# A change to a kernel

A Trainium2 kernel in raw Bass. Each change is traced through the code before it is run; then its result is given, and at the end why.

## The inputs

From the reference program:

~~~python
kernel_name = 'mk_flamingo_gated_d1_seqx_r4_f06d11'
~~~

The reference program's inputs, by name, type and shape:

~~~text
x: float32 [128, 128, 256]
ctx_768: float32 [128, 128, 192]
mask_BxS2_bf1: bool [128, 128]
g_xattn: float32 [1]
g_ffn: float32 [1]
L0_xattn_Wq: float32 [256, 256]
L0_xattn_Wk: float32 [192, 256]
L0_xattn_Wv: float32 [192, 256]
L0_xattn_Wo: float32 [256, 256]
L0_ffn_W1: float32 [1024, 256]
L0_ffn_b1: float32 [1024]
L0_ffn_W2: float32 [256, 1024]
L0_ffn_b2: float32 [256]
~~~

## The kernel

This version passes the check below. Parts that the changes do not touch are left out, as marked.

~~~python
from contextlib import ExitStack
import concourse.bass as bass
from concourse import mybir
F32 = mybir.dt.float32
F16 = mybir.dt.float16
BF16 = mybir.dt.bfloat16
I32 = mybir.dt.int32
U8 = mybir.dt.uint8
ACT = mybir.ActivationFunctionType
ALU = mybir.AluOpType
AX = mybir.AxisListType
HEADS = 16
EPS = 1e-5
NEWTON = 3
RSQRT_SEED = float(0x5F3759DF)
LN_PARTS = 5 + 3 * NEWTON
SEED_PARTS = 4
ROOT_PARTS = 2 + 4 * NEWTON
class Group:
    def __init__(self, half, parity):
        self.half, self.parity = half, parity
    def after(self, k):
        s = self.parity + k
        return Group(self.half + s // 2, s % 2)
    @property
    def n(self):
        return self.half * 2 + self.parity
    def batch(self, b):
        return self.half * 4 + (2 * self.parity + b)
def bass_gated_cross_attention_ternary_ffn(
    nc: bass.Bass, x, ctx_in, mask, g_xattn, g_ffn, wq, wk, wv, wo, w1, b1, w2, b2, out
):
    B, S, D = x.shape
    C = ctx_in.shape[2]
    FF = w1.shape[0]
    P = 128
    HD = D // HEADS
    KD = D // P
    CK = C // 2
    WS = 64.0
    T = 2 * S
    NG = B // 2
    UH = 4
    UNITS = HEADS // UH
    VW = 2 * (HD + 1)
    VH = HD + 1
    VC = 32
    SK = 64
    FB = FF // P
    QB = 4
    NQ = B // QB
    SCALE = float(HD) ** -0.5
    HR = 3 * HD
    SR = HR + 2
    RB = 64
    RK = 64
    MOVES = 5
    MAX_UNIT = 64.0
    LAG = 2
    HBUF = 4
    assert S == P and D == KD * P and CK <= P and C == 2 * CK and UH * S == 512 and B % 8 == 0 and FB % HBUF == 0
    x_v = x.rearrange("b s d -> s b d")
    out_v = out.rearrange("b s d -> s b d")
    ctx_v = ctx_in.rearrange("b s c -> s b c")
    with ExitStack() as top:
        def sem(name):
            return top.enter_context(nc.semaphore(name))
        def sb(name, shape, dt, where=top):
            return where.enter_context(nc.sbuf_tensor(name, shape, dt))
        xres = sb("xres", [P, B, D], F32)
        ident = sb("ident", [P, P], F32)
        ident16 = sb("ident16", [P, P], F16)
# ... lines 73 to 82 left out
        one = ExitStack()
        qk_rows = [None] * 2
        for p in range(2):
            qk_rows[p] = sb(f"qk_rows{p}", [P, 2, HEADS // KD, 2, KD, S], F16, one)
        wq16 = sb("wq16", [P, 2, KD, D], F16, one)
        wk16 = sb("wk16", [CK, 2, 2, D], F16, one)
# ... lines 89 to 98 left out
        QL, KH, QH, KL = range(4)
        qk16 = [sb(f"qk16_{p}", [P, 2, 4, KD, S], F16, one) for p in range(2)]
        v16_all = [sb(f"v16_{p}", [P, 2 * HEADS * VW + VC], F16, one) for p in range(2)]
        v16 = [v[:, 0:2 * HEADS * VW].rearrange("p (b h c) -> p b h c", b=2, h=HEADS) for v in v16_all]
        prob = [sb(f"prob{p}", [P, UH * S], F32, one) for p in range(UNITS)]
        wq_raw = prob[0][:].rearrange("p (k n) -> p k n", k=KD)
        wk_raw = prob[1][0:CK].rearrange("p (k n) -> p k n", k=2)
# ... lines 106 to 111 left out
        rsum = sb("rsum", [P, 2, HEADS], F32, one)
        attn = [sb(f"attn{p}", [P, HEADS, HD], F32, one) for p in range(2)]
        attnT16 = sb("attnT16", [P, 2, KD, T], F16, one)
        maskT = attn[0][:].rearrange("p h d -> p (h d)")[:, 0:P]
# ... lines 116 to 133 left out
        bank = [top.enter_context(nc.psum_tensor(f"bank{i}", [P, 512], F32)) for i in range(8)]
# ... lines 135 to 146 left out
        mask_counted = sem("mask_counted")
        mask_set = sem("mask_set")
        masks_picked, v_masked = sem("masks_picked"), sem("v_masked")
        gates_in = sem("gates_in")
        gates_set, gate_scaled = sem("gates_set"), sem("gate_scaled")
        x_in = sem("x_in")
        ctx_loaded = [sem(f"ctx_loaded{p}") for p in range(2)]
        ln_step = sem("ln_step")
        ln_ready, ln_done = sem("ln_ready"), sem("ln_done")
        seed_step, root_seeded, root_step = sem("seed_step"), sem("root_seeded"), sem("root_step")
        x_split, x_transposed, xT_copied = sem("x_split"), sem("x_transposed"), sem("xT_copied")
        ctx_split, ctx_transposed, ctxT_copied = sem("ctx_split"), sem("ctx_transposed"), sem("ctxT_copied")
        q_made, q_high, q_split = sem("q_made"), sem("q_high"), sem("q_split")
        k_made, k_high, k_split = sem("k_made"), sem("k_high"), sem("k_split")
        v_made, v_high, v_split = sem("v_made"), sem("v_high"), sem("v_split")
        qk_moved = [sem(f"qk_moved{b}") for b in range(2)]
        weights_high, weights_split = sem("weights_high"), sem("weights_split")
        rough_scored, max_taken = sem("rough_scored"), sem("max_taken")
        max_rounded, max_split = sem("max_rounded"), sem("max_split")
        max_transposed, maxT_copied = sem("max_transposed"), sem("maxT_copied")
        max_moved = [sem(f"max_moved{b}") for b in range(2)]
        scored, exp_done, prob_split = sem("scored"), sem("exp_done"), sem("prob_split")
        weighed, sums_taken, norm_done = sem("weighed"), sem("sums_taken"), sem("norm_done")
        attn_transposed, attnT_high, attnT_split = sem("attn_transposed"), sem("attnT_high"), sem("attnT_split")
        projected, x1_done = sem("projected"), sem("x1_done")
        ffn_in, b1_in, ffn_b2_in = sem("ffn_in"), sem("b1_in"), sem("ffn_b2_in")
        w_step, w_summed, w_ternary = sem("w_step"), sem("w_summed"), sem("w_ternary")
        w_transposed, wT_copied = sem("w_transposed"), sem("wT_copied")
        b2_scaled = sem("b2_scaled")
        y_step, y_ready, y_done = sem("y_step"), sem("y_ready"), sem("y_done")
        y_transposed, y_high, y_split = sem("y_transposed"), sem("y_high"), sem("y_split")
        biased = sem("biased")
        h_made, gelu_done, h_split = sem("h_made"), sem("gelu_done"), sem("h_split")
        h_used, y_added = sem("h_used"), sem("y_added")
        y_out = [sem(f"y_out{p}") for p in range(2)]
        NC_SETS = 3
        pj_halves = pj_bank[:].rearrange("p (b n) -> p b n", b=2)
        def halves_of(g, i):
            return qk16[g.parity][:, :, i].rearrange("p b m s -> p b (m s)")
        def rows_of(g, b, rows, i):
            return qk_rows[g.parity][rows, b, :, i].rearrange("d j m s -> d j (m s)")
        def move_q(sp, g, b, split, free):
            if free is not None:
                sp.wait_ge(scored, free)
            sp.wait_ge(q_split, split)
            sp.dma_start(rows_of(g, b, slice(0, HD), 0), qk16[g.parity][:, b, QH].rearrange("p m s -> p (m s)")
                         ).then_inc(qk_moved[b], 16)
        def move_k(sp, g, b, split):
            sp.wait_ge(k_split, split)
            sp.dma_start(rows_of(g, b, slice(0, HD), 1), qk16[g.parity][:, b, KH].rearrange("p m s -> p (m s)")
                         ).then_inc(qk_moved[b], 16)
            for r, i in ((HD, QL), (2 * HD, QH), (RB, KH)):
                sp.dma_start(qk_rows[g.parity][r:r + HD, b].rearrange("d j i m s -> d j (i m s)"),
                             qk16[g.parity][:, b, i:i + 2].rearrange("p i m s -> p (i m s)")).then_inc(qk_moved[b], 16)
        def move_max(sp, g, b, copied):
            sp.wait_ge(maxT_copied, copied)
            sp.dma_start(qk_rows[g.parity][HR:SR, b].rearrange("d j i m s -> d (j i m s)"), smaxT[b][:]).then_inc(max_moved[b], 16)
        def load_x(sp, half):
            sp.dma_start(xres[:, bass.ds(half * QB, QB), :], x_v[:, bass.ds(half * QB, QB), :]).then_inc(x_in, 16)
        def load_ctx(sp, g):
            sp.dma_start(ctx_sb[g.parity][:], ctx_v[:, bass.ds(g.batch(0), 2), :]).then_inc(
                ctx_loaded[g.parity], 16)
        def sp_group(sp, g, left):
            first = isinstance(g.half, int) and g.n == 0
            def held(value):
                return value if isinstance(value, int) else sp.snap(value)
            split1, split2 = held(g.n + 2), held(g.n + 3)
            scored_before = None if first else held(2 * UNITS * g.n)
            scored_b0 = held((g.n + 3) * (2 * UNITS) - 5 * UNITS)
            max_b1, max_b0 = held(g.batch(1) + 1), held(g.batch(0) + 3)
            x_past = held(g.half + 3) if g.parity == 0 else None
            if left >= 3:
                sp.wait_ge(ctx_transposed, split1)
                load_ctx(sp, g.after(3))
            if first:
                sp.wait_ge(rough_scored, UNITS + 1)
            if left >= 1:
                move_q(sp, g.after(1), 1, split1, scored_before)
                move_k(sp, g.after(1), 1, split1)
            move_max(sp, g, 1, max_b1)
            if left >= 2:
                move_q(sp, g.after(2), 0, split2, scored_b0)
            if g.parity == 0 and left >= 6:
                sp.wait_ge(ln_ready, x_past)
                load_x(sp, g.half + 3)
            if left >= 1:
                move_max(sp, g.after(1), 0, max_b0)
            if left >= 2:
                move_k(sp, g.after(2), 0, split2)
        def halves(x, part):
            return x.bitcast(F16)[:, (1, 0)[part]::2]
        def transpose_x(pe, g, tr_free):
            for busy in tr_free:
                pe.wait_ge(*busy)
            pe.wait_ge(x_split, g.n + 1)
            for part in range(2):
                for k in range(KD):
                    for b in range(2):
                        o = ((part * KD + k) * 2 + b) * S
                        last = pe.transpose(pv_bank[1][:].bitcast(F16)[:, o:o + S],
                                            halves(xln[:, b, k * P:(k + 1) * P], part), ident16[:])
            last.then_inc(x_transposed, 1)
            return [(xT_copied, g.n + 1)]
        def transpose_ctx(pe, g, tr_free):
            for busy in tr_free:
                pe.wait_ge(*busy)
            pe.wait_ge(ctx_split, g.n + 1)
            for part in range(2):
                for k in range(2):
                    for b in range(2):
                        o = ((part * 2 + k) * 2 + b) * S
                        last = pe.transpose(tr_bank[0:CK].bitcast(F16)[:, o:o + S],
                                            halves(ctx_sb[g.parity][:, b, k * CK:(k + 1) * CK], part), ident16[:])
            last.then_inc(ctx_transposed, 1)
            return [(ctxT_copied, g.n + 1)]
        SPLIT = ((0, 0), (0, 1), (1, 0))
        def by_batch(m):
            return pj_bank[:].rearrange("p (b m s) -> p m b s", m=KD, b=2)[:, m]
        def typed(x, part):
            return x.bitcast((BF16, F16)[part])
        def project_q(pe, g, m):
            if m == 0:
                pe.wait_ge(xT_copied, g.n + 1)
            for k in range(KD):
                for i, (wp, xp) in enumerate(SPLIT):
                    last = pe.matmul(by_batch(m), wq16[:, wp, k, m * P:(m + 1) * P],
                                     typed(xT16[:, xp, k, :], xp).rearrange("p (b s) -> p b s", b=2),
                                     start=(k == 0 and i == 0 and m == 0), stop=(k == KD - 1 and i == 2),
                                     skip_group_check=True)
            if m == KD - 1:
                last.then_inc(q_made, 1)
        def project_k(pe, g, m):
            if m == 0:
                pe.wait_ge(ctxT_copied, g.n + 1)
            for k in range(2):
                for i, (wp, xp) in enumerate(SPLIT):
                    last = pe.matmul(by_batch(m), wk16[:, wp, k, m * P:(m + 1) * P],
                                     typed(ctxT16[g.parity][:, xp, k, :], xp).rearrange("p (b s) -> p b s", b=2),
                                     start=(k == 0 and i == 0 and m == 0), stop=(k == 1 and i == 2),
                                     skip_group_check=True)
            if m == KD - 1:
                last.then_inc(k_made, 1)
        def project_v(pe, g, b):
            for k in range(2):
                for i, (wp, xp) in enumerate(SPLIT):
                    last = pe.matmul(pv_bank[0][:, b * D:(b + 1) * D],
                                     typed(ctxT16[g.parity][:, xp, k, b * S:(b + 1) * S], xp),
                                     wv16[:, wp, k, :], start=(k == 0 and i == 0 and b == 0),
                                     stop=(k == 1 and i == 2), skip_group_check=True)
            if b == 1:
                last.then_inc(v_made, 1)
        def rough_free(pe, g, b, u):
            n = g.batch(b) * UNITS + u
            if not (isinstance(n, int) and n < 2):
                pe.wait_ge(max_taken, n - 1)
            if u == 0:
                pe.wait_ge(qk_moved[b], 16 * MOVES * (g.n + 1))
        def rough_head(pe, g, b, u, c):
            q, k = (qk_rows[g.parity][RB:RB + RK, b, (u * UH + c) // KD, i, c % KD, :] for i in (1, 0))
            return pe.matmul(sm_bank[u % 2][:, c * S:(c + 1) * S], q, k, start=True, stop=True)
        def rough_scores(pe, g, b, u):
            rough_free(pe, g, b, u)
            for c in range(UH):
                last = rough_head(pe, g, b, u, c)
            last.then_inc(rough_scored, 1)
        max_bank = (pv_bank[1], tr_bank)
        def transpose_max(pe, g, b, tr_free):
            for busy in tr_free:
                pe.wait_ge(*busy)
            n = g.batch(b)
            pe.wait_ge(max_split, n + 1)
            pe.transpose(max_bank[b][:, 0:S // 2].bitcast(F16), smax16_all[:, b, :],
                         ident16[:]).then_inc(max_transposed, 1)
            return [(maxT_copied, n + 1)]
        def scores(pe, g, b, u, rough=None):
            n = g.batch(b) * UNITS + u
            if rough is not None:
                rough_free(pe, *rough)
            if u == 0:
                pe.wait_ge(max_moved[b], 16 * (g.n + 1))
            if not (isinstance(n, int) and n < 2):
                pe.wait_ge(exp_done, n - 1)
            for c in range(UH):
                if rough is not None:
                    made = rough_head(pe, *rough, c)
                    if c == UH - 1:
                        made.then_inc(rough_scored, 1)
                q, k = (qk_rows[g.parity][0:SK, b, (u * UH + c) // KD, i, c % KD, :] for i in (0, 1))
                last = pe.matmul(st_bank[u % 2][:, c * S:(c + 1) * S], k, q, start=True, stop=True)
            last.then_inc(scored, 1)
        def weigh(pe, g, b, u):
            n = g.batch(b)
            pe.wait_ge(prob_split, n * UNITS + (u + 1))
            if b == 0 and u == 0:
                pe.wait_ge(v_masked, g.n + 1)
# ... lines 342 to 344 left out
            for c in range(UH):
# ... lines 346 to 348 left out
                v_high = v16_all[g.parity][:, first + VH:first + VH + VC]
                high = prob[u][:].bitcast(BF16)[:, 2 * c * S + 1:2 * (c + 1) * S:2]
                low = prob[u][:].bitcast(F16)[:, 2 * c * S:2 * (c + 1) * S:2]
                pe.matmul(o, high, v_high, start=True, stop=False)
                pe.matmul(o, high, v_low, start=False, stop=False)
                last = pe.matmul(o, low, v_high, start=False, stop=True)
            last.then_inc(weighed, 1)
        def transpose_attn(pe, g, tr_free):
            for busy in tr_free:
                pe.wait_ge(*busy)
            pe.wait_ge(norm_done, 2 * (g.n + 1))
            for k in range(KD):
                for b in range(2):
                    last = pe.transpose(tr_bank[:, k * T + b * S:k * T + (b + 1) * S],
                                        attn[b][:].rearrange("p h d -> p (h d)")[:, k * P:(k + 1) * P], ident[:])
            last.then_inc(attn_transposed, 1)
            return [(attnT_split, g.n + 1)]
        def project_out(pe, g, tr_free):
            for busy in tr_free:
                pe.wait_ge(*busy)
            pe.wait_ge(attnT_split, g.n + 1)
            for b in range(2):
                for k in range(KD):
                    for i, (wp, xp) in enumerate(SPLIT):
                        last = pe.matmul(tr_bank[:, b * D:(b + 1) * D], attnT16[:, xp, k, b * S:(b + 1) * S],
                                         wo16[:, wp, k, :], start=(b == 0 and k == 0 and i == 0),
                                         stop=(k == KD - 1 and i == 2), skip_group_check=True)
            last.then_inc(projected, 1)
            return [(x1_done, g.n + 1)]
        def pe_first(pe):
# ... lines 379 to 382 left out
            pe.matmul(st_bank[1][:, 0:B], ones[:], vmask, start=True, stop=True).then_inc(mask_counted, 1)
            g0, g1, g2 = Group(0, 0), Group(0, 1), Group(1, 0)
            pe.wait_ge(ln_done, 2)
            pv = transpose_x(pe, g0, [])
# ... lines 387 to 411 left out
        def pe_group(pe, g, left):
# ... lines 413 to 422 left out
            if left >= 2:
                pe.wait_ge(k_split, g.n + 2)
                tr = transpose_ctx(pe, g2, tr)
                project_q(pe, g2, 0)
            scores(pe, g, 0, 1, (g1, 0, 0) if left >= 1 else None)
            if not first:
                weigh(pe, before, 1, 3)
            if left >= 2:
                project_q(pe, g2, 1)
            tr = transpose_max(pe, g, 1, tr)
            scores(pe, g, 0, 2, (g1, 0, 1) if left >= 1 else None)
            weigh(pe, g, 0, 0)
            if left >= 3:
                pv = transpose_x(pe, g3, pv)
            scores(pe, g, 0, 3, (g1, 0, 2) if left >= 1 else None)
            weigh(pe, g, 0, 1)
            if not first:
                tr = transpose_attn(pe, before, tr)
            if left >= 2:
                pe.wait_ge(q_split, g.n + 3)
                project_k(pe, g2, 0)
            scores(pe, g, 1, 0, (g1, 0, 3) if left >= 1 else None)
            weigh(pe, g, 0, 2)
            if left >= 2:
                project_k(pe, g2, 1)
            scores(pe, g, 1, 1, (g1, 1, 0) if left >= 1 else None)
            weigh(pe, g, 0, 3)
            if left >= 1:
                pv = transpose_max(pe, g1, 0, pv)
            scores(pe, g, 1, 2, (g1, 1, 1) if left >= 1 else None)
            if not first:
                tr = project_out(pe, before, tr)
            for busy in pv:
                pe.wait_ge(*busy)
            weigh(pe, g, 1, 0)
            scores(pe, g, 1, 3, (g1, 1, 2) if left >= 1 else None)
            weigh(pe, g, 1, 1)
            if left >= 1:
# ... lines 461 to 463 left out
            if left == 0:
                for u in range(2, UNITS):
                    weigh(pe, g, 1, u)
                tr = transpose_attn(pe, g, tr)
                project_out(pe, g, tr)
        def permuted(w, m):
            return w[:, m * P:(m + 1) * P].rearrange("p (d j) -> p d j", d=HD)
        def permuted_raw(raw, m):
            return raw.rearrange("p (j m d) -> p m d j", m=KD, d=HD)[:, m]
        def apply_x(act, g):
            act.wait_ge(ln_ready, g.half + 1)
            if not (isinstance(g.half, int) and g.n == 0):
                act.wait_ge(x_transposed, g.n)
            for b in range(2):
                r = 2 * g.parity + b
                act.activation(xln[:, b, :], row_of(g.batch(b)), ACT.Identity, bias=norm[:, 1, r:r + 1],
                               scale=norm[:, 0, r:r + 1]).then_inc(ln_done, 1)
        def copy_xT(act, g):
            act.wait_ge(x_transposed, g.n + 1)
            if not (isinstance(g.half, int) and g.n == 0):
                act.wait_ge(q_made, g.n)
            act.copy(xT16[:].rearrange("p i k t -> p (i k t)"), pv_bank[1][:].bitcast(F16)).then_inc(xT_copied, 1)
        def copy_ctxT(act, g):
            act.wait_ge(ctx_transposed, g.n + 1)
            if not (isinstance(g.half, int) and g.n < 2):
                act.wait_ge(v_made, g.n - 1)
            act.copy(ctxT16[g.parity][:].rearrange("p i k t -> p (i k t)"),
                     tr_bank[0:CK].bitcast(F16)).then_inc(ctxT_copied, 1)
        def high_q(act, g):
            act.wait_ge(q_made, g.n + 1)
            if not (isinstance(g.half, int) and g.n < 2):
                for b in range(2):
                    act.wait_ge(qk_moved[b], 16 * MOVES * (g.n - 1))
            act.activation(halves_of(g, QH), pj_halves, ACT.Identity, bias=0.0,
                           scale=1.0 / WS).then_inc(q_high, 1)
        def high_k(act, g):
            act.wait_ge(k_made, g.n + 1)
            act.activation(halves_of(g, KH), pj_halves, ACT.Identity, bias=0.0,
                           scale=1.0 / WS).then_inc(k_high, 1)
        def high_v(act, g):
            act.wait_ge(v_made, g.n + 1)
            if not (isinstance(g.half, int) and g.n < 2):
                act.wait_ge(weighed, 2 * UNITS * (g.n - 1))
            act.wait_ge(masks_picked, g.n + 1)
            for b in range(2):
                last = act.activation(v16[g.parity][:, b, :, VH:VH + HD],
                                      pv_bank[0][:, b * D:(b + 1) * D].rearrange("p (h d) -> p h d", h=HEADS),
                                      ACT.Identity, bias=0.0, scale=masks[g.parity][:, b:b + 1])
            last.then_inc(v_high, 1)
        def copy_maxT(act, g, b):
            n = g.batch(b)
            act.wait_ge(max_transposed, n + 1)
            if not (isinstance(g.half, int) and g.n == 0):
                act.wait_ge(max_moved[b], 16 * g.n)
            act.copy(smaxT[b][:],
                     max_bank[b][0:4 * HEADS, 0:S // 2].bitcast(F16)).then_inc(maxT_copied, 1)
        def exponentials(act, g, b, u):
            n = g.batch(b) * UNITS + u
            act.wait_ge(scored, n + 1)
            if not (isinstance(n, int) and n < UNITS):
                act.wait_ge(weighed, n - (UNITS - 1))
            act.activation(prob[u][:], st_bank[u % 2][:], ACT.Exp, bias=0.0,
                           scale=masks[g.parity][:, 2 + b:3 + b]).then_inc(exp_done, 1)
        def copy_attnT(act, g):
            act.wait_ge(attn_transposed, g.n + 1)
            if not (isinstance(g.half, int) and g.n == 0):
                act.wait_ge(projected, g.n)
            act.copy(attnT16[:, 0].rearrange("p k t -> p (k t)"), tr_bank[:]).then_inc(attnT_high, 1)
        def high_weights(act):
            act.wait_ge(weights_in, 16 * 4)
            for i, (raw, w) in enumerate(((wq_raw, wq16), (wk_raw, wk16), (wv_raw, wv16), (wo_raw, wo16))):
                for k in range(2):
                    if i >= 2:
                        last = act.activation(w[:, 0, k, :], raw[:, k, :], ACT.Identity, bias=0.0, scale=WS)
                        continue
                    for m in range(KD):
                        last = act.activation(permuted(w[:, 0, k], m), permuted_raw(raw[:, k], m), ACT.Identity,
                                              bias=0.0, scale=WS)
                last.then_inc(weights_high, 1)
        def act_first(act):
            g0, g1 = Group(0, 0), Group(0, 1)
            apply_x(act, g0)
            act.wait_ge(gates_in, 32)
# ... lines 547 to 556 left out
            copy_ctxT(act, g1)
            apply_x(act, g0.after(2))
            high_q(act, g1)
            copy_xT(act, g0.after(2))
            copy_maxT(act, g0, 0)
            high_k(act, g1)
            apply_x(act, g0.after(3))
        def act_group(act, g, left):
            first = isinstance(g.half, int) and g.n == 0
            g1, g2, g3 = g.after(1), g.after(2), g.after(3)
            before, g4 = g.after(-1), g.after(4)
            exponentials(act, g, 0, 0)
# ... lines 569 to 622 left out
        def row_of(batch):
            return xres[:, bass.ds(batch, 1), :].rearrange("p o d -> p (o d)")
        def norm_x(dve, half, parts):
            for i in parts:
                if i == 0:
                    dve.wait_ge(x_in, 16 * (half + 1))
                if i == LN_PARTS - 2 and not (isinstance(half, int) and half == 0):
                    dve.wait_ge(ln_done, QB * half)
                rows = [row_of(half * QB + b) for b in range(QB)] if i == 0 else ()
                ln_part(dve, i, rows, ln_step, half * (LN_PARTS - 1), ln_ready)
# ... lines 633 to 679 left out
        def low_x(pool, g):
            pool.wait_ge(ln_done, 2 * (g.n + 1))
            x = xln[:].rearrange("p b d -> p (b d)")
            pool.tensor_tensor(x.bitcast(F16)[:, 0::2], x, x.bitcast(BF16)[:, 1::2], ALU.subtract).then_inc(x_split, 1)
        def low_ctx(pool, g):
            pool.wait_ge(ctx_loaded[g.parity], 16 * (g.half + 1))
            x = ctx_sb[g.parity][:].rearrange("p b c -> p (b c)")
            pool.tensor_tensor(x.bitcast(F16)[:, 0::2], x, x.bitcast(BF16)[:, 1::2], ALU.subtract).then_inc(ctx_split, 1)
        def low_attn(dve, g):
            dve.wait_ge(attnT_high, g.n + 1)
            dve.tensor_tensor(attnT16[:, 1].rearrange("p k t -> p (k t)"), tr_bank[:],
                              attnT16[:, 0].rearrange("p k t -> p (k t)"), ALU.subtract).then_inc(attnT_split, 1)
        def low_q(dve, g):
            dve.wait_ge(q_high, g.n + 1)
            dve.scalar_tensor_tensor(halves_of(g, QL), pj_halves, 1.0 / WS,
                                     halves_of(g, QH), ALU.mult,
                                     ALU.subtract).then_inc(q_split, 1)
        def low_k(dve, g):
            dve.wait_ge(k_high, g.n + 1)
            dve.scalar_tensor_tensor(halves_of(g, KL), pj_halves, 1.0 / WS,
                                     halves_of(g, KH), ALU.mult,
                                     ALU.subtract).then_inc(k_split, 1)
        def low_weights(dve):
            for i, (raw, w) in enumerate(((wq_raw, wq16), (wk_raw, wk16), (wv_raw, wv16), (wo_raw, wo16))):
                dve.wait_ge(weights_high, i + 1)
                for k in range(2):
                    if i >= 2:
                        last = dve.scalar_tensor_tensor(w[:, 1, k, :], raw[:, k, :], WS, w[:, 0, k, :], ALU.mult,
                                                        ALU.subtract)
                        continue
                    for m in range(KD):
                        last = dve.scalar_tensor_tensor(permuted(w[:, 1, k], m), permuted_raw(raw[:, k], m), WS,
                                                        permuted(w[:, 0, k], m), ALU.mult, ALU.subtract)
                last.then_inc(weights_split, 1)
        def pick_masks(pool, g):
            if not (isinstance(g.half, int) and g.n < 2):
                pool.wait_ge(weighed, 2 * UNITS * (g.n - 1))
            pool.tensor_tensor(masks[g.parity][:].rearrange("p (i b) -> p i b", i=2),
                               ve[:, :, bass.ds(g.batch(0), 2)],
                               ones[:, 0:4].rearrange("p (i b) -> p i b", i=2), ALU.mult).then_inc(masks_picked, 1)
            pool.wait_ge(masks_picked, g.n + 1)
            pool.tensor_tensor(v16[g.parity][:, :, :, VH + HD], vone[:].unsqueeze(1).to_broadcast([P, 2, HEADS]),
                               masks[g.parity][:, 0:2].unsqueeze(2).to_broadcast([P, 2, HEADS]),
                               ALU.mult).then_inc(v_masked, 1)
        def low_v(dve, g):
            dve.wait_ge(v_high, g.n + 1)
            for b in range(2):
                last = dve.scalar_tensor_tensor(
                    v16[g.parity][:, b, :, 0:HD],
                    pv_bank[0][:, b * D:(b + 1) * D].rearrange("p (h d) -> p h d", h=HEADS),
                    masks[g.parity][:, b:b + 1], v16[g.parity][:, b, :, VH:VH + HD], ALU.mult, ALU.subtract)
            last.then_inc(v_split, 1)
        def take_max(dve, g, b, u):
            n = g.batch(b) * UNITS + u
            dve.wait_ge(rough_scored, n + 1)
            dve.tensor_reduce(smax[:, b, u * UH:(u + 1) * UH],
                              sm_bank[u % 2][:].rearrange("p (h j) -> p h j", h=UH), AX.X,
                              ALU.max).then_inc(max_taken, 1)
        def round_max(dve, g, b):
            n = g.batch(b)
            dve.wait_ge(max_taken, (n + 1) * UNITS)
            dve.tensor_scalar(smax16[:, b, 0, :, 0], smax[:, b, :].rearrange("p (j m) -> p j m", m=KD), 1.0 / MAX_UNIT, None,
                              ALU.mult).then_inc(max_rounded, 1)
        def low_max(dve, g, b):
            n = g.batch(b)
            dve.wait_ge(max_rounded, n + 1)
            dve.scalar_tensor_tensor(smax16[:, b, 1, :, 0], smax[:, b, :].rearrange("p (j m) -> p j m", m=KD),
                                     1.0 / MAX_UNIT, smax16[:, b, 0, :, 0], ALU.mult, ALU.subtract).then_inc(max_split, 1)
        def sum_weighed(dve, g, b):
            n = g.batch(b)
            dve.wait_ge(weighed, (n + 1) * UNITS)
            pv = pv_bank[b][:].rearrange("p (h c) -> p h c", h=HEADS)
            dve.reciprocal(rsum[:, b, :], pv[:, :, HD]).then_inc(sums_taken, 1)
        def normalise(dve, g, b):
            dve.wait_ge(sums_taken, g.batch(b) + 1)
            if not (isinstance(g.half, int) and g.n == 0):
                dve.wait_ge(attn_transposed, g.n)
            pv = pv_bank[b][:].rearrange("p (h c) -> p h c", h=HEADS)
            dve.tensor_tensor(attn[b][:], pv[:, :, 0:HD], rsum[:, b, :].unsqueeze(2).to_broadcast([P, HEADS, HD]),
                              ALU.mult).then_inc(norm_done, 1)
        def add_attention(dve, g):
            dve.wait_ge(projected, g.n + 1)
            if isinstance(g.half, int) and g.n == 0:
                dve.wait_ge(gate_scaled, 1)
            rows = xres[:, bass.ds(g.batch(0), 2), :]
            dve.scalar_tensor_tensor(rows, tr_bank[:].rearrange("p (b d) -> p b d", b=2), gate_xw, rows, ALU.mult,
                                     ALU.add).then_inc(x1_done, 1)
        def dve_first(dve):
# ... lines 768 to 770 left out
            for p in range(2):
                dve.memset(qk_rows[p][32:64, :, :, 0].rearrange("p b j m s -> p (b j) (m s)"), 0.0).then_inc(pads_set, 1)
                dve.memset(v16_all[p][:], 0.0).then_inc(pads_set, 1)
            dve.wait_ge(mask_in, 16)
# ... lines 775 to 787 left out
            dve.wait_ge(gates_set, 1)
            dve.tensor_scalar(gates[:, 0:1], gates[:, 2:3], 1.0 / WS, None, ALU.mult).then_inc(gate_scaled, 1)
            low_k(dve, g0)
            norm_x(dve, 1, range(0, LN_PARTS - 2))
# ... lines 792 to 809 left out
            def norm(i):
                if left == 0:
                    norm_y(dve, Group(0, 0), (i,))
                if g.parity == 1 and left >= 6 and i < SEED_PARTS:
                    seed_x(dve, g.half + 3, i)
# ... lines 815 to 871 left out
        def low_prob(pool, g, b, u):
            n = g.batch(b) * UNITS + u
            pool.wait_ge(exp_done, n + 1)
            pool.tensor_tensor(prob[u][:].bitcast(F16)[:, 0::2], prob[u][:], prob[u][:].bitcast(BF16)[:, 1::2],
                               ALU.subtract).then_inc(prob_split, 1)
# ... lines 877 to 893 left out
        def over_pairs(engine, do, pairs, apart=1):
            for s in range(2):
                do(engine, Group(0, s), 2 * pairs - 1 - s)
            with engine.Fori(1, pairs - apart) as i:
                for s in range(2):
                    do(engine, Group(i, s), 2 * apart + 1 - s)
            for r in range(pairs - apart, pairs):
                for s in range(2):
                    do(engine, Group(r, s), 2 * (pairs - r) - 1 - s)
        def over_groups(engine, do, apart=1):
            over_pairs(engine, do, NG // 2, apart)
        def steps(engine, do):
            over_pairs(engine, do, NQ // 2)
        def sum_weights(dve, i):
            dve.wait_ge(ffn_in, 16 * 2)
            dve.tensor_reduce(wstat[:, i:i + 1], (w1_raw, w2_raw)[i][:].rearrange("p a b -> p (a b)"), AX.X,
                              ALU.add, apply_absolute_value=True).then_inc(w_step, 1)
        def thresholds(dve):
            dve.wait_ge(w_summed, 1)
            dve.tensor_scalar(wstat[:, 2:4], h_bank[0][:, 0:2], 0.5 / float(FF * D), 0.5e-8, ALU.mult,
                              ALU.max).then_inc(w_step, 1)
            dve.wait_ge(w_step, 3)
            dve.tensor_scalar(wstat[:, 4:6], wstat[:, 2:4], -1.0, None, ALU.mult).then_inc(w_step, 1)
            dve.wait_ge(w_step, 4)
        def make_ternary(dve, i):
            raw, tern = ((w1_raw, w1_t), (w2_raw, w2_t))[i]
            flat = raw[:].rearrange("p a b -> p (a b)")
            if i:
                dve.wait_ge(w_ternary, i)
            dve.tensor_scalar(w_neg[:], flat, wstat[:, 4 + i:5 + i], None, ALU.is_lt).then_inc(w_step, 1)
            dve.wait_ge(w_step, 5 + i)
            dve.scalar_tensor_tensor(tern[:].rearrange("p a b -> p (a b)"), flat, wstat[:, 2 + i:3 + i],
                                     w_neg[:], ALU.is_gt, ALU.subtract).then_inc(w_ternary, 1)
        def scale_b2(dve):
            dve.wait_ge(ffn_b2_in, 16)
            dve.tensor_scalar(b2g[:], b2_sb[:], gate_f, None, ALU.mult).then_inc(b2_scaled, 1)
        def prepare_weights_pe(pe):
            pe.wait_ge(w_step, 2)
# ... lines 932 to 950 left out
        def prepare_weights_act(act):
            flat = [w1T[:, k, :] for k in range(KD)] + [
                w2T[:, 4 * q:4 * q + 4, :].rearrange("p f d -> p (f d)") for q in range(FB // 4)]
            for q, dst in enumerate(flat):
                act.wait_ge(w_transposed, q + 1)
                act.copy(dst, y_bank[0][q % 2][:].bitcast(F16)).then_inc(wT_copied, 1)
                if q == 1:
                    act.wait_ge(b1_in, 16)
                    for f in range(LAG):
                        gelu(act, Group(0, 0), f)
        def norm_y(dve, g, parts):
            for i in parts:
                if i == LN_PARTS - 2:
                    if isinstance(g.half, int) and g.n == 0:
                        dve.wait_ge(ln_done, B)
                    else:
                        dve.wait_ge(y_done, QB * g.n)
                rows = [row_of(g.n * QB + b) for b in range(QB)] if i == 0 else ()
                ln_part(dve, i, rows, y_step, g.n * (LN_PARTS - 1), y_ready)
        def apply_y(act, g, batches):
            act.wait_ge(y_ready, g.n + 1)
            if not (isinstance(g.half, int) and g.n == 0):
                act.wait_ge(y_transposed, KD * g.n)
            for b in batches:
                act.activation(yln[:, b, :], row_of(g.n * QB + b), ACT.Identity, bias=norm[:, 1, b:b + 1],
                               scale=norm[:, 0, b:b + 1]).then_inc(y_done, 1)
        def transpose_y(pe, g):
            pe.wait_ge(y_done, QB * (g.n + 1))
            for k in range(KD):
                if not (isinstance(g.half, int) and g.n == 0):
                    pe.wait_ge(y_split, KD * g.n)
                for b in range(QB):
                    last = pe.transpose(yt_bank[k][:, b * S:(b + 1) * S], yln[:, b, k * P:(k + 1) * P], ident[:])
                last.then_inc(y_transposed, 1)
        def high_y(act, g):
            for k in range(KD):
                act.wait_ge(y_transposed, KD * g.n + (k + 1))
                if k == 0 and not (isinstance(g.half, int) and g.n < 2):
                    act.wait_ge(h_made, FB * (g.n - 1))
                act.copy(y16[g.parity][:, 0, k, :], yt_bank[k][:]).then_inc(y_high, 1)
        def low_y(dve, g):
            for k in range(KD):
                dve.wait_ge(y_high, KD * g.n + (k + 1))
                dve.tensor_tensor(y16[g.parity][:, 1, k, :], yt_bank[k][:], y16[g.parity][:, 0, k, :],
                                  ALU.subtract).then_inc(y_split, 1)
# ... lines 996 to 1008 left out
        def gelu(act, g, f):
            n = g.n * FB + f
            act.wait_ge(h_made, n + 1)
            if not (isinstance(n, int) and n < HBUF):
                act.wait_ge(h_used, n - (HBUF - 1))
            act.activation(hid[f % HBUF][:], h_bank[f % 2][:], ACT.Gelu, bias=b1_sb[:, f:f + 1]).then_inc(gelu_done, 1)
        def low_h(dve, g, f):
            n = g.n * FB + f
            dve.wait_ge(gelu_done, n + 1)
            dve.tensor_tensor(hidl[f % HBUF][:], hid[f % HBUF][:], hid[f % HBUF][:].bitcast(BF16)[:, 1::2],
                              ALU.subtract).then_inc(h_split, 1)
        def second(pe, g, f):
            n = g.n * FB + f
            if f == 0 and not (isinstance(g.half, int) and g.n < 2):
                pe.wait_ge(y_added, QB * (g.n - 1))
            pe.wait_ge(h_split, n + 1)
            for b in range(QB):
                o = y_bank[g.parity][b // 2][:, (b % 2) * D:(b % 2 + 1) * D]
                high = hid[f % HBUF][:].bitcast(BF16)[:, 2 * b * S + 1:2 * (b + 1) * S:2]
                pe.matmul(o, high, w2T[:, f, :], start=(f == 0 and b % 2 == 0), stop=False, skip_group_check=True)
                last = pe.matmul(o, hidl[f % HBUF][:, b * S:(b + 1) * S], w2T[:, f, :], start=False,
                                 stop=(f == FB - 1), skip_group_check=True)
            last.then_inc(h_used, 1)
        def pe_step(pe, g, left):
            first = isinstance(g.half, int) and g.n == 0
            for f in range(FB):
# ... lines 1035 to 1040 left out
                elif not first:
                    second(pe, g.after(-1), FB - LAG + f)
                if f == FB - 2 and left >= 1:
                    transpose_y(pe, g.after(1))
            if left == 0:
                for f in range(FB - LAG, FB):
                    second(pe, g, f)
        def act_step(act, g, left):
            first = isinstance(g.half, int) and g.n == 0
            for f in range(FB):
                if not (first and f < LAG):
                    gelu(act, g, f)
                if f in (4, 5) and left >= 1:
                    apply_y(act, g.after(1), range((f - 4) * QB // 2, (f - 3) * QB // 2))
                if f == FB - 2 and left >= 1:
                    high_y(act, g.after(1))
        def add_y(dve, g, batches):
            dve.wait_ge(h_used, FB * (g.n + 1))
            dve.wait_ge(biased, g.n + 1)
            if not (isinstance(g.half, int) and g.n < 2):
                dve.wait_ge(y_out[g.parity], 16 * g.half)
            for b in batches:
                o = y_bank[g.parity][b // 2][:, (b % 2) * D:(b % 2 + 1) * D]
                dve.scalar_tensor_tensor(ystage[g.parity][:, b, :], o, gate_f,
                                         xres[:, bass.ds(g.n * QB + b, 1), :].rearrange("p o d -> p (o d)"),
                                         ALU.mult, ALU.add).then_inc(y_added, 1)
        def dve_step(dve, g, left):
            first = isinstance(g.half, int) and g.n == 0
            for f in range(FB):
                low_h(dve, g, f)
                if f < 4 and left >= 1:
                    norm_y(dve, g.after(1), (range(0, 2), range(2, 6), range(6, 10), range(10, LN_PARTS))[f])
                if f in (4, 5) and not first:
                    add_y(dve, g.after(-1), range((f - 4) * QB // 2, (f - 3) * QB // 2))
                if f == FB - 2 and left >= 1:
                    low_y(dve, g.after(1))
            if left == 0:
                add_y(dve, g, range(QB))
        def pool_step(pool, g, left):
            pool.wait_ge(y_done, QB * (g.n + 1))
            rows = xres[:, bass.ds(g.n * QB, QB), :]
            pool.tensor_tensor(rows, rows, b2g[:].unsqueeze(1).to_broadcast([P, QB, D]), ALU.add).then_inc(biased, 1)
        def sp_step(sp, g, left):
            sp.wait_ge(y_added, QB * (g.n + 1))
            sp.dma_start(out_v[:, bass.ds(g.n * QB, QB), :], ystage[g.parity][:]).then_inc(y_out[g.parity], 16)
        block = top.enter_context(nc.Block())
        @block.sync
        def _(sp):
            sp.dma_start(escale.bitcast(U8)[:, 0:S], mask).then_inc(mask_in, 16)
            load_x(sp, 0)
            load_ctx(sp, Group(0, 0))
            sp.dma_start(wq_raw, wq.rearrange("(k p) n -> p k n", p=P)).then_inc(weights_in, 16)
            sp.dma_start(wk_raw, wk.rearrange("(k p) n -> p k n", p=CK)).then_inc(weights_in, 16)
            sp.dma_start(wv_raw, wv.rearrange("(k p) n -> p k n", p=CK)).then_inc(weights_in, 16)
            sp.dma_start(wo_raw, wo.rearrange("(k p) n -> p k n", p=P)).then_inc(weights_in, 16)
            load_ctx(sp, Group(0, 1))
            sp.dma_start(gates[:, 0:1], g_xattn.partition_broadcast(P)).then_inc(gates_in, 16)
            sp.dma_start(gates[:, 1:2], g_ffn.partition_broadcast(P)).then_inc(gates_in, 16)
            sp.wait_ge(ln_ready, 1)
            load_x(sp, 1)
            sp.wait_ge(ctx_transposed, 1)
            load_ctx(sp, Group(1, 0))
            sp.wait_ge(pads_set, 4)
            sp.wait_ge(k_rows_set, 2)
            for b in range(2):
                move_q(sp, Group(0, 0), b, 1, None)
                move_k(sp, Group(0, 0), b, 1)
            sp.wait_ge(ln_ready, 2)
            load_x(sp, 2)
            sp.wait_ge(rough_scored, 1)
            move_max(sp, Group(0, 0), 0, 1)
            sp.wait_ge(k_rows_set, 4)
            move_q(sp, Group(0, 1), 0, 2, None)
            move_k(sp, Group(0, 1), 0, 2)
            over_groups(sp, sp_group, 3)
            sp.wait_ge(scored, 2 * UNITS * (NG - 1))
            sp.dma_start(w1_raw[:], w1.rearrange("(f p) d -> p f d", p=P)).then_inc(ffn_in, 16)
            sp.dma_start(w2_raw[:], w2.rearrange("(k p) f -> p k f", p=P)).then_inc(ffn_in, 16)
            sp.wait_ge(x1_done, NG)
            with nc.allow_non_contiguous_dma(reason="1024 biases, one a row"):
                sp.dma_start(b1_sb[:], b1.rearrange("(f p) -> p f", p=P)).then_inc(b1_in, 16)
            sp.dma_start(b2_sb[:], b2.partition_broadcast(P)).then_inc(ffn_b2_in, 16)
            steps(sp, sp_step)
            for p in range(2):
                sp.wait_ge(y_out[p], 16 * (NQ // 2))
        @block.gpsimd
        def _(pool):
            pool.memset(minus1[:], -1.0)
            pool.memset(one5[:], 1.5).then_inc(root_step, 1)
# ... lines 1130 to 1136 left out
            def clear_rows(p):
                pool.memset(qk_rows[p][RB:P].rearrange("p b j i m s -> p (b j i m s)"), 0.0).then_inc(k_rows_set, 1)
                pool.memset(qk_rows[p][32:64, :, :, 1].rearrange("p b j m s -> p (b j) (m s)"),
                            -MAX_UNIT).then_inc(k_rows_set, 1)
            low_ctx(pool, Group(0, 0))
            pool.wait_ge(ctx_split, 1)
            clear_rows(0)
            pool.wait_ge(k_rows_set, 2)
            low_x(pool, Group(0, 0))
            low_ctx(pool, Group(0, 1))
            pool.wait_ge(x_split, 1)
            pool.wait_ge(ctx_split, 2)
# ... lines 1149 to 1151 left out
            pool.wait_ge(mask_set, 1)
            pick_masks(pool, Group(0, 0))
            low_x(pool, Group(0, 1))
            low_ctx(pool, Group(1, 0))
            low_x(pool, Group(1, 0))
            for i in range(8):
                root_x(pool, 2, i)
# ... lines 1159 to 1162 left out
        def _(pe):
            pe_first(pe)
            over_groups(pe, pe_group, 2)
            prepare_weights_pe(pe)
            steps(pe, pe_step)
        @block.scalar
        def _(act):
            act_first(act)
            over_groups(act, act_group, 2)
            act.wait_ge(x1_done, NG)
            apply_y(act, Group(0, 0), range(QB))
            high_y(act, Group(0, 0))
            prepare_weights_act(act)
            steps(act, act_step)
        @block.vector
        def _(dve):
            dve_first(dve)
            over_groups(dve, dve_group, 3)
            dve.wait_ge(x1_done, NG)
            thresholds(dve)
            make_ternary(dve, 0)
            low_y(dve, Group(0, 0))
            make_ternary(dve, 1)
            scale_b2(dve)
            steps(dve, dve_step)
_INS = ["x", "ctx_768", "mask_BxS2_bf1", "g_xattn", "g_ffn", "L0_xattn_Wq", "L0_xattn_Wk", "L0_xattn_Wv",
        "L0_xattn_Wo", "L0_ffn_W1", "L0_ffn_b1", "L0_ffn_W2", "L0_ffn_b2"]
_OUTS = [((128, 128, 256), "float32")]
def kernel(**inputs):
# ... lines 1192 to 1197 left out
    for name in _INS:
        a = _np.ascontiguousarray(inputs[name])
        arrays[f"in_{name}_dram"] = a
        args.append(nc.dram_tensor(f"in_{name}_dram", a.shape, _mybir.dt.from_np(a.dtype), kind="ExternalInput").ap())
    for i, (shape, dtype) in enumerate(_OUTS):
        dt = _mybir.dt.from_np(_np.dtype(dtype))
        args.append(nc.dram_tensor(f"out_{i}_dram", shape, dt, kind="ExternalOutput").ap())
# ... lines 1205 to 1209 left out
~~~

## The check

Each version is built for the chip and then run in the instruction-level simulator with its race detector on. The run must end, and the outputs must be finite and agree with the reference within bounds. A version can fail by a data race, a semaphore race, a deadlock, NaN or inf, wrong values, a read of memory that it has not written, or a refusal by the build. The simulator fills memory that was never written with NaN and refuses most reads of bytes that still belong to an earlier tile.

## Change 1, to the kernel above

~~~diff
--- before.py
+++ after.py
@@ -54,7 +54,7 @@
     SR = HR + 2
     RB = 64
     RK = 64
-    MOVES = 5
+    MOVES = 4
     MAX_UNIT = 64.0
     LAG = 2
     HBUF = 4
@@ -159,7 +159,8 @@
         q_made, q_high, q_split = sem("q_made"), sem("q_high"), sem("q_split")
         k_made, k_high, k_split = sem("k_made"), sem("k_high"), sem("k_split")
         v_made, v_high, v_split = sem("v_made"), sem("v_high"), sem("v_split")
-        qk_moved = [sem(f"qk_moved{b}") for b in range(2)]
+        rough_moved = [[sem(f"rough_moved{p}{b}") for b in range(2)] for p in range(2)]
+        qk_moved = [[sem(f"qk_moved{p}{b}") for b in range(2)] for p in range(2)]
         weights_high, weights_split = sem("weights_high"), sem("weights_split")
         rough_scored, max_taken = sem("rough_scored"), sem("max_taken")
         max_rounded, max_split = sem("max_rounded"), sem("max_split")
@@ -185,19 +186,22 @@
             return qk16[g.parity][:, :, i].rearrange("p b m s -> p b (m s)")
         def rows_of(g, b, rows, i):
             return qk_rows[g.parity][rows, b, :, i].rearrange("d j m s -> d j (m s)")
-        def move_q(sp, g, b, split, free):
+        def move_rough(sp, g, b, high):
+            sp.wait_ge(q_high, high)
+            sp.wait_ge(k_high, high)
+            sp.dma_start(qk_rows[g.parity][RB:RB + HD, b].rearrange("d j i m s -> d j (i m s)"),
+                         qk16[g.parity][:, b, KH:QH + 1].rearrange("p i m s -> p (i m s)")).then_inc(rough_moved[g.parity][b], 16)
+        def move_qk(sp, g, b, split, free):
             if free is not None:
                 sp.wait_ge(scored, free)
             sp.wait_ge(q_split, split)
-            sp.dma_start(rows_of(g, b, slice(0, HD), 0), qk16[g.parity][:, b, QH].rearrange("p m s -> p (m s)")
-                         ).then_inc(qk_moved[b], 16)
-        def move_k(sp, g, b, split):
             sp.wait_ge(k_split, split)
-            sp.dma_start(rows_of(g, b, slice(0, HD), 1), qk16[g.parity][:, b, KH].rearrange("p m s -> p (m s)")
-                         ).then_inc(qk_moved[b], 16)
-            for r, i in ((HD, QL), (2 * HD, QH), (RB, KH)):
+            for i, half in ((0, QH), (1, KH)):
+                sp.dma_start(rows_of(g, b, slice(0, HD), i), qk16[g.parity][:, b, half].rearrange("p m s -> p (m s)")
+                             ).then_inc(qk_moved[g.parity][b], 16)
+            for r, i in ((HD, QL), (2 * HD, QH)):
                 sp.dma_start(qk_rows[g.parity][r:r + HD, b].rearrange("d j i m s -> d j (i m s)"),
-                             qk16[g.parity][:, b, i:i + 2].rearrange("p i m s -> p (i m s)")).then_inc(qk_moved[b], 16)
+                             qk16[g.parity][:, b, i:i + 2].rearrange("p i m s -> p (i m s)")).then_inc(qk_moved[g.parity][b], 16)
         def move_max(sp, g, b, copied):
             sp.wait_ge(maxT_copied, copied)
             sp.dma_start(qk_rows[g.parity][HR:SR, b].rearrange("d j i m s -> d (j i m s)"), smaxT[b][:]).then_inc(max_moved[b], 16)
@@ -220,19 +224,19 @@
                 load_ctx(sp, g.after(3))
             if first:
                 sp.wait_ge(rough_scored, UNITS + 1)
+            move_max(sp, g, 1, max_b1)
             if left >= 1:
-                move_q(sp, g.after(1), 1, split1, scored_before)
-                move_k(sp, g.after(1), 1, split1)
-            move_max(sp, g, 1, max_b1)
+                move_qk(sp, g.after(1), 1, split1, scored_before)
             if left >= 2:
-                move_q(sp, g.after(2), 0, split2, scored_b0)
+                for b in range(2):
+                    move_rough(sp, g.after(2), b, split2)
             if g.parity == 0 and left >= 6:
                 sp.wait_ge(ln_ready, x_past)
                 load_x(sp, g.half + 3)
             if left >= 1:
                 move_max(sp, g.after(1), 0, max_b0)
             if left >= 2:
-                move_k(sp, g.after(2), 0, split2)
+                move_qk(sp, g.after(2), 0, split2, scored_b0)
         def halves(x, part):
             return x.bitcast(F16)[:, (1, 0)[part]::2]
         def transpose_x(pe, g, tr_free):
@@ -300,7 +304,7 @@
             if not (isinstance(n, int) and n < 2):
                 pe.wait_ge(max_taken, n - 1)
             if u == 0:
-                pe.wait_ge(qk_moved[b], 16 * MOVES * (g.n + 1))
+                pe.wait_ge(rough_moved[g.parity][b], 16 * (g.half + 1))
         def rough_head(pe, g, b, u, c):
             q, k = (qk_rows[g.parity][RB:RB + RK, b, (u * UH + c) // KD, i, c % KD, :] for i in (1, 0))
             return pe.matmul(sm_bank[u % 2][:, c * S:(c + 1) * S], q, k, start=True, stop=True)
@@ -323,6 +327,7 @@
             if rough is not None:
                 rough_free(pe, *rough)
             if u == 0:
+                pe.wait_ge(qk_moved[g.parity][b], 16 * MOVES * (g.half + 1))
                 pe.wait_ge(max_moved[b], 16 * (g.n + 1))
             if not (isinstance(n, int) and n < 2):
                 pe.wait_ge(exp_done, n - 1)
@@ -493,7 +498,8 @@
             act.wait_ge(q_made, g.n + 1)
             if not (isinstance(g.half, int) and g.n < 2):
                 for b in range(2):
-                    act.wait_ge(qk_moved[b], 16 * MOVES * (g.n - 1))
+                    act.wait_ge(rough_moved[g.parity][b], 16 * g.half)
+                    act.wait_ge(qk_moved[g.parity][b], 16 * MOVES * g.half)
             act.activation(halves_of(g, QH), pj_halves, ACT.Identity, bias=0.0,
                            scale=1.0 / WS).then_inc(q_high, 1)
         def high_k(act, g):
@@ -1103,15 +1109,17 @@
             sp.wait_ge(pads_set, 4)
             sp.wait_ge(k_rows_set, 2)
             for b in range(2):
-                move_q(sp, Group(0, 0), b, 1, None)
-                move_k(sp, Group(0, 0), b, 1)
+                move_rough(sp, Group(0, 0), b, 1)
+            for b in range(2):
+                move_qk(sp, Group(0, 0), b, 1, None)
             sp.wait_ge(ln_ready, 2)
             load_x(sp, 2)
             sp.wait_ge(rough_scored, 1)
             move_max(sp, Group(0, 0), 0, 1)
             sp.wait_ge(k_rows_set, 4)
-            move_q(sp, Group(0, 1), 0, 2, None)
-            move_k(sp, Group(0, 1), 0, 2)
+            for b in range(2):
+                move_rough(sp, Group(0, 1), b, 2)
+            move_qk(sp, Group(0, 1), 0, 2, None)
             over_groups(sp, sp_group, 3)
             sp.wait_ge(scored, 2 * UNITS * (NG - 1))
             sp.dma_start(w1_raw[:], w1.rearrange("(f p) d -> p f d", p=P)).then_inc(ffn_in, 16)
~~~

### Trace

1. Hunks in diff order.
 - `MOVES` goes from 5 to 4.
 - `qk_moved[b]` becomes `qk_moved[p][b]`; `rough_moved[p][b]` is new. That is 6 more semaphores.
 - `move_q`/`move_k` become `move_rough` (rows 64..79 of `qk_rows`) and `move_qk` (rows 0..47).
 - `sp_group`: `move_max(g,1)` now precedes the group g+1 batch-1 move. Rough rows of g+2 go out for both batches. `move_qk(g+2,0)` comes last.
 - `rough_free` waits `rough_moved`; `scores` waits `qk_moved`.
 - `high_q` waits both.
 - The SP prologue is reordered the same way.

2. Are the moved bytes the same? HD = 256/16 = 16 and `QL, KH, QH, KL = range(4)`. The old loop had `(RB, KH)` with `i:i+2` = halves 1:3; the new slice `KH:QH + 1` is also 1:3. Plane 0 of rows 64..79 gets KH and plane 1 gets QH, and `rough_head` takes q from plane 1 and k from plane 0. `move_qk` sends QH and KH to rows 0..15, QL/KH to 16..31 and QH/KL to 32..47. All five old transfers exist, split 1 + 4, so `MOVES = 4` matches. Source and destination shapes are the old ones.

3. Are the sources complete when read? `move_rough` reads only KH and QH, written by `high_q` and `high_k`, and it waits `q_high` and `k_high`. For group g+2 the value is `split2` = n+3, the count after that group's increment. The prologue uses 1 for group 0 and 2 for group 1. The concurrent `low_q`/`low_k` write QL and KL, outside the slice 1:3, and only read QH and KH. `move_qk` waits `q_split` and `k_split`, which cover all four halves. No unordered read here.

4. Can `qk16` be overwritten while a move still reads it? `high_q` for group n ≥ 2 waits, for both b, `rough_moved[g.parity][b]` ≥ 16·half and `qk_moved[g.parity][b]` ≥ 64·half. Group 2 (half 1, parity 0) waits 16 and 64, exactly group 0's totals; group 5 (half 2, parity 1) waits 32 and 128, the totals of groups 1 and 3. `high_k` of the same group waits `k_made`, and its projection follows PE's wait on that group's `q_split`, which follows `q_high`. `low_q` and `low_k` follow the high parts. Closed by the two waits in `high_q`.

5. Can different DMA increments meet one wait? The Trainium skill's DMA page warns that partial increments from two transfers sharing a semaphore can fill a count. On `rough_moved[p][b]`, the transfer for g+2 needs `q_high` n+3, which needs the earlier total, so one transfer is in flight. On `qk_moved[p][b]` four transfers share a semaphore, but every wait is for all four (a multiple of 64), and the next four need `q_split` of the later group, hence `high_q`'s wait. No intermediate count is tested.

6. Does `move_rough(g+2)` overwrite rough rows that PE still reads? Target: `qk_rows[g.parity][64:80]`, both b. Last reader: rough (g,1,3). No wait on `rough_scored` stands in `move_rough`. In the same `sp_group`, however, `move_max(sp, g, 1, max_b1)` comes earlier and waits `maxT_copied` ≥ batch(1)+1 = 2n+2. That copy needs `max_transposed`, the transpose needs `max_split` 2n+2, `low_max` needs `max_rounded`, and `round_max` needs `max_taken` ≥ (2n+2)·4 = 8(n+1). Each `take_max` needs its `rough_scored`. For n = 0 that is 8 rough units, all of group 0. Thus all rough reads of g precede the write, and the wait in `move_max` is enough to close it.

7. Do rows 0..47 keep their reader order? `move_qk(g+1,1)` waits `scored` ≥ 8n, all of group g-1. `move_qk(g+2,0)` waits `scored_b0` = 8(n+3)-20 = 8n+4, i.e. batch 0 of group g. At n = 0 the first needs none, and the second waits 4. Closed.

8. Did moving `move_max` lose a wait? Rows 48..49 of parity g, batch 1 were last read by scores (g-2,1). The old order had `scored` ≥ 8n just before. Now the previous `sp_group` (g-1) has executed `move_qk(g,1)` with `scored` ≥ 8(n-1), which covers group g-2. SP executes those waits in order. For n = 0 and 1 there is no earlier reader. `move_max(g+1,0)` formerly followed the 8n+4 wait; its old reader is scores (g-1,0), covered by `scored` ≥ 8n in `move_qk(g+1,1)`. For group 0 the buffer of group 1 is fresh. Both hold.

9. Initial contents: rows 80..127 are zeroed by `clear_rows`, rows 32..63 padded by `dve_first` and `clear_rows`. The prologue keeps `pads_set` 4 and `k_rows_set` 2 before group 0, and `k_rows_set` 4 before both batches of group 1's rough move. Nothing unwritten is read.

10. Do the consumers wait for the right arrivals? Rough (g,b,0) waits 16·(half+1), with group 1 needing 16 on parity 1. `scores` at u = 0 waits 64·(half+1) and `max_moved`. Both batches' rough waits occur on PE before later units. Tail: left = 1 issues group NG-1's batch-1 move and its batch-0 max; left = 0 issues only its batch-1 max. The rough rows of NG-1 went out at left = 2. Every group gets 1 + 4 moves per batch.

11. Is there a cycle? In group 0, SP stops at `maxT_copied` 2. PE reaches `transpose_max(g,1)` after scores (0,0,1) with rough (1,0,0), which needs `rough_moved[1][0]`, issued in the prologue. In a middle group g the same rough needs group g-1's `move_rough(g+1)`, gated by `q_high`/`k_high` n+2 from `project_k` in PE group g-1, already passed. Scores (g,1,0) need `qk_moved` from `sp_group` g-1 and the max move now issued first. `move_rough(g+2)` needs `project_k(g2)`, printed beside scores (g,1,0) and needing nothing later from SP. After it, `move_max(g+1,0)` serves scores of g+1. The prologue keeps `move_max(0,0)` ahead of group 1, as `act_first` copies it before `high_k(g1)`. No cycle in printed lines; the bodies of `act_group` and `dve_group` are partly left out.

12. After the loop, `w1_raw` and `w2_raw` load at `scored` ≥ 8(NG-1). Their placement is left out, but by then PE has consumed every move of group NG-2; the change adds no later write to that parity.

13. Weighing: no fault was found. The riskiest new access is `move_rough(g+2)` over group g's rough rows, closed by `sp.wait_ge(maxT_copied, copied)` in the preceding `move_max`. The residual risk is engine order in left-out lines. The forecast is that the version passes.

Verdict before the run: it passes the check (chance of passing: 88 in 100).

### Result

The version passed the check.

## Why change 1 passed

A near version failed with a semaphore race:

~~~text
SemaphoreRace: SP (I-97) increments semaphore 141:rough_moved1 from 16 to 32 and is not ordered after PE (I-1137)'s wait for it >= 16, which can be met by SP (I-73) (incremented it to 16) and also by this update: on hardware the wait may pass after either.
~~~

From that version to this one (the hunks that bear on the fault; one other is left out):

~~~diff
--- before.py
+++ after.py
@@ -160,6 +160,6 @@
         k_made, k_high, k_split = sem("k_made"), sem("k_high"), sem("k_split")
         v_made, v_high, v_split = sem("v_made"), sem("v_high"), sem("v_split")
-        rough_moved = [sem(f"rough_moved{b}") for b in range(2)]
-        qk_moved = [sem(f"qk_moved{b}") for b in range(2)]
+        rough_moved = [[sem(f"rough_moved{p}{b}") for b in range(2)] for p in range(2)]
+        qk_moved = [[sem(f"qk_moved{p}{b}") for b in range(2)] for p in range(2)]
         weights_high, weights_split = sem("weights_high"), sem("weights_split")
         rough_scored, max_taken = sem("rough_scored"), sem("max_taken")
@@ -187,11 +187,9 @@
         def rows_of(g, b, rows, i):
             return qk_rows[g.parity][rows, b, :, i].rearrange("d j m s -> d j (m s)")
-        def move_rough(sp, g, b, high, free):
-            if free is not None:
-                sp.wait_ge(rough_scored, free)
+        def move_rough(sp, g, b, high):
             sp.wait_ge(q_high, high)
             sp.wait_ge(k_high, high)
             sp.dma_start(qk_rows[g.parity][RB:RB + HD, b].rearrange("d j i m s -> d j (i m s)"),
-                         qk16[g.parity][:, b, KH:QH + 1].rearrange("p i m s -> p (i m s)")).then_inc(rough_moved[b], 16)
+                         qk16[g.parity][:, b, KH:QH + 1].rearrange("p i m s -> p (i m s)")).then_inc(rough_moved[g.parity][b], 16)
         def move_qk(sp, g, b, split, free):
             if free is not None:
@@ -201,8 +199,8 @@
             for i, half in ((0, QH), (1, KH)):
                 sp.dma_start(rows_of(g, b, slice(0, HD), i), qk16[g.parity][:, b, half].rearrange("p m s -> p (m s)")
-                             ).then_inc(qk_moved[b], 16)
+                             ).then_inc(qk_moved[g.parity][b], 16)
             for r, i in ((HD, QL), (2 * HD, QH)):
                 sp.dma_start(qk_rows[g.parity][r:r + HD, b].rearrange("d j i m s -> d j (i m s)"),
-                             qk16[g.parity][:, b, i:i + 2].rearrange("p i m s -> p (i m s)")).then_inc(qk_moved[b], 16)
+                             qk16[g.parity][:, b, i:i + 2].rearrange("p i m s -> p (i m s)")).then_inc(qk_moved[g.parity][b], 16)
         def move_max(sp, g, b, copied):
             sp.wait_ge(maxT_copied, copied)
@@ -220,5 +218,4 @@
             scored_before = None if first else held(2 * UNITS * g.n)
             scored_b0 = held((g.n + 3) * (2 * UNITS) - 5 * UNITS)
-            roughs = held((g.n + 1) * (2 * UNITS))
             max_b1, max_b0 = held(g.batch(1) + 1), held(g.batch(0) + 3)
             x_past = held(g.half + 3) if g.parity == 0 else None
@@ -233,5 +230,5 @@
             if left >= 2:
                 for b in range(2):
-                    move_rough(sp, g.after(2), b, split2, roughs)
+                    move_rough(sp, g.after(2), b, split2)
             if g.parity == 0 and left >= 6:
                 sp.wait_ge(ln_ready, x_past)
@@ -308,5 +305,5 @@
                 pe.wait_ge(max_taken, n - 1)
             if u == 0:
-                pe.wait_ge(rough_moved[b], 16 * (g.n + 1))
+                pe.wait_ge(rough_moved[g.parity][b], 16 * (g.half + 1))
         def rough_head(pe, g, b, u, c):
             q, k = (qk_rows[g.parity][RB:RB + RK, b, (u * UH + c) // KD, i, c % KD, :] for i in (1, 0))
@@ -331,5 +328,5 @@
                 rough_free(pe, *rough)
             if u == 0:
-                pe.wait_ge(qk_moved[b], 16 * MOVES * (g.n + 1))
+                pe.wait_ge(qk_moved[g.parity][b], 16 * MOVES * (g.half + 1))
                 pe.wait_ge(max_moved[b], 16 * (g.n + 1))
             if not (isinstance(n, int) and n < 2):
@@ -502,6 +499,6 @@
             if not (isinstance(g.half, int) and g.n < 2):
                 for b in range(2):
-                    act.wait_ge(rough_moved[b], 16 * (g.n - 1))
-                    act.wait_ge(qk_moved[b], 16 * MOVES * (g.n - 1))
+                    act.wait_ge(rough_moved[g.parity][b], 16 * g.half)
+                    act.wait_ge(qk_moved[g.parity][b], 16 * MOVES * g.half)
             act.activation(halves_of(g, QH), pj_halves, ACT.Identity, bias=0.0,
                            scale=1.0 / WS).then_inc(q_high, 1)
@@ -1122,5 +1119,5 @@
             sp.wait_ge(k_rows_set, 4)
             for b in range(2):
-                move_rough(sp, Group(0, 1), b, 2, None)
+                move_rough(sp, Group(0, 1), b, 2)
             move_qk(sp, Group(0, 1), 0, 2, None)
             over_groups(sp, sp_group, 3)
~~~

The riskiest place is a semaphore that two groups' moves raise. In the near version both groups of a pair raised `rough_moved[b]`. The prologue sent group 1's `move_rough` after `move_max(sp, Group(0, 0), 0, 1)`, whose `maxT_copied` wait proves only batch 0's rough scores. PE's wait for 16 at group 0, batch 1 could still be pending, and nothing ordered the raise from 16 to 32 after the raise to 16, so it could also meet that wait. That is the pair in the message, I-97 against I-1137: the near version's second raise of `rough_moved[1]` is group 1's, and PE waits for 16 on it only at group 0. The rule that decides is the message's: a later increment that the wait did not count must be ordered after the wait or after the increments that the wait counted.

Here `rough_moved[g.parity][b]` sends group 1 to another semaphore. The next raise of group 0's is group 2's, issued after `move_max(sp, g, 1, max_b1)`. That wait needs `max_taken` 8, hence all eight rough units of group 0, which PE issues after its waits. The same line orders group g+2's overwrite of the rough rows, so the dropped `roughs` wait is not missed.

`qk_moved[g.parity][b]` is covered the same way: the next four moves need `scored` 8n+4 for batch 0 and 8(n+1) for batch 1, both past PE's wait.

The trace in hindsight. Step 6 gives one order that is enough: the chain from `maxT_copied` 2n+2 to `max_taken` 8(n+1) puts every rough read of a group, and so PE's waits before them, ahead of the next raise of that semaphore. Step 7 does this for `scored` at 8n and 8n+4. Step 5 asked whether different increments can meet one wait, and its answer is also enough: the next raise needs `high_q`'s wait for the earlier total, so it is ordered after the increments that PE's wait counted, which the near version did not ensure for group 1's raise; steps 6 and 7 order it after PE's wait as well. Steps 11 and 12 leaned on left-out lines: the engine order in `act_group` and `dve_group`, and the placement of `w1_raw` and `w2_raw`. The pass settles both doubts for the simulator; the chip was not run.

To carry over. When one transfer's semaphore is split so that a later group's move can be issued earlier, check for each wait that the next increment of that same semaphore is ordered after the wait or after the increments that the wait counted. If two groups can be under way together, a semaphore per parity gives that order only with a wait chain back to the consumer or to the completion of the earlier transfers on that semaphore.
